# A change to a kernel

A Trainium2 kernel in Tile for eight cores. Each change is traced through the code before it is run; then its result is given, and at the end why.

## The inputs

From the reference program:

~~~python
kernel_name = 'mk_adaln_d1_jaxref_r8_888ff4'
~~~

The reference program's inputs, by name, type and shape, before any split over the cores:

~~~text
L0_attn_x: bfloat16 [1, 2048, 256]
L0_attn_rms_w: bfloat16 [256]
L0_attn_wq: bfloat16 [256, 256]
L0_attn_wk: bfloat16 [256, 64]
L0_attn_wv: bfloat16 [256, 64]
L0_attn_wo: bfloat16 [256, 256]
L0_ffn_gate_weight: bfloat16 [16, 256]
L0_ffn_e_score_correction_bias: bfloat16 [16]
L0_ffn_gate_w: bfloat16 [16, 128, 256]
L0_ffn_up_w: bfloat16 [16, 128, 256]
L0_ffn_down_w: bfloat16 [16, 256, 128]
L0_ffn_sh_gate_w: bfloat16 [256, 256]
L0_ffn_sh_up_w: bfloat16 [256, 256]
L0_ffn_sh_down_w: bfloat16 [256, 256]
L0_c: bfloat16 [1, 256]
L0_wmod: bfloat16 [256, 1536]
~~~

## The kernel

This version passes the check below.

~~~python
import ml_dtypes
import numpy as np
import concourse.bass as bass
from concourse import mybir
from concourse.libnrt import PhysicalAddress, get_dma_mask_from_physical
A = mybir.AluOpType
F = mybir.ActivationFunctionType
X = mybir.AxisListType.X
BF = mybir.dt.bfloat16
F32 = mybir.dt.float32
HF = mybir.dt.float16
AX8 = ("core_a", "core_b", "hbm")
NEG = -1e30
CFG = {'acp': ['V', 'V'], 'x2c': ['V', 'A'], 'dg': ['V', 'V'], 'h': ['V', 'A'], 'r2': ['A', 'P'], 'wdir': [(0, 0), (0, 1), (0, 2), (0, 3), (1, 0), (1, 1)], 'wpool': [(0, 6), (0, 7), (0, 8), (1, 1), (1, 2), (1, 8)]}
LAST = 1
ORDER = """
max:0 wpc rs2c modq modb gs kr pws pwsc trigA xid:1 red:0:3 xid:0 vaug red:0:1 red:0:0 score:0 gate red:0:2 qh:1:0 qh:1:1 sub:0:1 natdg sub:0:3 exp:0:1 spin:8
spin:0 sub:0:2 exp:0:3 sub:0:0 spin:3 exp:0:2 spin:2 max:1 exp:0:0 pack red:1:3 spin:14 gab packc red:1:0
spin:1 pv:0:1 gbc red:1:2 pv:0:2 trigB pv:0:3 pv:0:0 red:1:1 woG score:1 recip:0 at:0 sub:1:3 sub:1:1 exp:1:3
atr:0 sub:1:0 acp:0 exp:1:1 sub:1:2 waitA aout:0 dsh exp:1:0 pv:1:3 bn:0 pv:1:1 spin:7 exp:1:2 aggr:0 spin:17
pv:1:0 x2c:0 r2:0 pv:1:2 shw spin:16 recip:1 spin:4 table dg:0 spin:20 at:1 z2:0 h2:0:0 waitB atr:1 acp:1
spin:5 h2:0:1 aout:1 logits:0 gu:0:0 bn:1 tanh:0 rsc:0 R:0:0 gu:0:1 aggr:1 R:0:1 R:0:2 silu:0:0 vadd:1 nm:1
R:0:4 R:0:3 r2:1 gu:0:2 x2c:1 R:0:5 R:0:6 uc:0:0 gu:0:7 R:0:7 dg:1 silu:0:1 act:0:0 R:0:8 silu:0:2 R:0:9 z2:1
spin:22 uc:0:1 R:0:10 gu:0:5 h2:1:0 h2:1:1 act:0:1 R:0:11 silu:0:7 down:0:0 R:0:12 silu:0:5 logits:1 R:0:13
gu:1:5 tanh:1 uc:0:7 R:1:0 rsc:1 uc:0:2 wtr:0 gu:1:7 R:1:1 act:0:7 R:1:2 wcp:0 silu:1:5 R:1:3 R:1:4 uc:0:5
gu:0:3 R:1:5 act:0:2 silu:1:7 R:1:6 uc:1:5 R:1:7 gu:1:2 silu:0:3 R:1:8 act:0:5 R:1:9 uc:1:7 w:0 gu:0:6 R:1:10
silu:1:2 R:1:11 act:1:7 uc:0:3 gu:1:3 R:1:12 uc:1:2 R:1:13 silu:0:6 act:1:5 wtr:1 gu:1:6 silu:1:3 wcp:1 uc:0:6
act:1:2 act:1:3 gu:0:8 silu:1:6 gu:0:4 uc:1:6 act:0:6 silu:0:8 w:1 gu:1:4 act:1:6 silu:0:4 act:0:8 uc:0:4
gu:1:0 act:0:3 silu:1:4 gu:1:8 act:1:4 silu:1:0 act:0:4 wei:0:2 gu:1:1 wei:0:3 silu:1:8 wei:0:7 act:1:0
down:0:3 uc:1:8 wei:0:1 down:0:2 silu:1:1 wei:0:4 wei:0:8 down:0:1 wei:0:5 act:1:1 down:0:7 wei:0:6 down:0:4
down:0:8 down:0:5 act:1:8 down:0:6 down:1:0 wei:1:3 fin:0 wei:1:2 wei:1:7 down:1:3 wei:1:5 wei:1:6 down:1:7
wei:1:1 wei:1:4 down:1:5 down:1:2 down:1:6 wei:1:8 down:1:4 down:1:1 down:1:8 fin:1
"""
def input_shard_spec():
    return {
        "L0_ffn_gate_w": (AX8, None, None),
        "L0_ffn_up_w": (AX8, None, None),
        "L0_ffn_down_w": (AX8, None, None),
        "L0_ffn_sh_gate_w": (AX8, None),
        "L0_ffn_sh_up_w": (AX8, None),
        "L0_ffn_sh_down_w": (AX8, None),
    }
def _tables():
    d = np.arange(16)
    inv = 1.0 / 10000.0 ** (np.arange(0, 16, 2) / 16.0)
    sgn = np.where(d % 2 == 0, -1.0, 1.0)
    rope = np.zeros((8, 128, 896), np.float32)
    mask = np.zeros((8, 128, 288 + 512), np.float32)
    i = np.arange(32)[:, None]
    for c in range(8):
        pos = 256 * c - 64 + np.arange(320)
        ang = np.maximum(pos, 0)[None, :] * inv[d // 2][:, None]
        cos, sin = np.cos(ang), np.sin(ang) * sgn[:, None]
        q = np.concatenate([0.25 * cos[:, 64:], -0.25 * sin[:, 64:]], 0)
        rope[c, :, 0:256] = np.tile(q, (4, 1))
        rope[c, :, 256:576] = np.tile(cos, (8, 1))
        rope[c, :, 576:896] = np.tile(np.concatenate([sin, -sin], 0), (4, 1))
        jj = np.arange(96)[None, :]
        for v in range(3):
            ok = (jj >= i) & (jj <= i + 64)
            if c == 0 and v < 2:
                ok = ok & (jj >= 64 - 32 * v)
            mask[c, :, 96 * v : 96 * v + 96] = np.tile(np.where(ok, 0.0, NEG), (4, 1))
        j = np.arange(128)[None, :]
        for v in range(2):
            for t in range(2):
                qi = 32 * t + i
                ok = (j >= qi) & (j <= qi + 64)
                if c == 0 and v == 0:
                    ok = ok & (j >= 64)
                o = 288 + (v * 2 + t) * 128
                mask[c, :, o : o + 128] = np.tile(np.where(ok, 0.0, NEG), (4, 1))
    ident = np.eye(128, dtype=np.float32)
    onehot = np.tile(np.eye(32, dtype=np.float32), (4, 4))
    const = np.concatenate([ident, onehot], 1)
    b = ml_dtypes.bfloat16
    return rope.astype(np.float16), mask.astype(b), const.astype(b)
def kernel(tc, ins, outs):
    nc = tc.nc
    S, V, G, T, SP = nc.scalar, nc.vector, nc.gpsimd, nc.tensor, nc.sync
    x_d = ins["L0_attn_x"][0]
    out = outs[0]
    rope_np, mask_np, const_np = _tables()
    rope_d = nc.inline_tensor(rope_np, name="rope_t")
    mask_d = nc.inline_tensor(mask_np, name="mask_t")
    const_d = nc.inline_tensor(const_np, name="const_t")
    with (
        tc.sbuf_pool(name="sb", bufs=1) as sb,
        tc.sbuf_pool(name="wk", bufs=3) as wk,
        tc.psum_pool(name="ps", bufs=8) as ps,
        tc.tile_pool(name="dr", bufs=1, space=bass.MemoryType.DRAM) as dr,
    ):
        def bank(name, dt=F32):
            return ps.tile([128, 512 if dt == F32 else 1024], dt, name=name, tag="bk")
        def sbt(shape, dt, name):
            return sb.tile(shape, dt, name=name)
        warm = sbt([128, 512], BF, "warm")
        G.memset(warm[:], 0.0)
        epsln = sbt([128, 2], F32, "epsln")
        G.memset(epsln[:, 0:1], 1e-5)
        G.memset(epsln[:, 1:2], 1e-6)
        mhalf = sbt([128, 1], F32, "mhalf")
        G.memset(mhalf[:], -0.5)
        onesm = sbt([128, 128], BF, "onesm")
        G.memset(onesm[:], 1.0 / 256.0)
        xh = sbt([128, 256], BF, "xh")
        G.memset(xh[64:128, :], 0.0)
        gs8 = sbt([128, 2, 8], F32, "gs8")
        G.memset(gs8[:], NEG)
        vaug = sbt([128, 4, 4, 17], HF, "vaug")
        G.memset(vaug[:], 1.0)
        S.preload_act_table_set("natural_log_exp_and_others")
        xt = sbt([128, 2, 256], BF, "xt")
        const = sbt([128, 256], BF, "const")
        crt = sbt([128, 2], BF, "crt")
        rmt = sbt([128, 2], BF, "rmt")
        gwn = sbt([32, 128], BF, "gwn")
        wmod = sbt([128, 2, 1536], BF, "wmod")
        wm_d = ins["L0_wmod"].rearrange("(c p) n -> p c n", p=128)
        natg = sbt([128, 2, 256], BF, "natg")
        natu = sbt([128, 2, 256], BF, "natu")
        natd = sbt([128, 2, 2, 128], BF, "natd")
        nats = sbt([96, 256], BF, "nats")
        wq = sbt([128, 2, 256], BF, "wq")
        wkb = sbt([128, 2, 64], BF, "wkb")
        wvb = sbt([128, 2, 64], BF, "wvb")
        wo = sbt([128, 2, 256], BF, "wo")
        rope = sbt([128, 896], HF, "rope")
        mask = sbt([128, 800], BF, "mask")
        biasb = sbt([128, 16], BF, "biasb")
        for arm in tc.SwitchCoreId([mybir.EngineType.SP], n=128):
            rank = arm.logical % 8
            halo = (rank + 7) % 8 * 256 + 192
            SP.dma_start(out=xt[:], in_=x_d[rank * 256 : rank * 256 + 256, :].rearrange("(t p) f -> p t f", p=128))
            SP.dma_start(out=crt[:], in_=ins["L0_c"].rearrange("o (c p) -> p (o c)", p=128))
            SP.dma_start(out=xh[0:64, :], in_=x_d[halo : halo + 64, :])
            SP.dma_start(out=wmod[:, :, 0:512], in_=wm_d[:, :, 0:512])
            SP.dma_start(out=const[:], in_=const_d[:])
            SP.dma_start(out=rmt[:], in_=ins["L0_attn_rms_w"].rearrange("(c p) -> p c", p=128))
            SP.dma_start(out=wkb[:], in_=ins["L0_attn_wk"].rearrange("(c p) n -> p c n", p=128))
            SP.dma_start(out=wq[:], in_=ins["L0_attn_wq"].rearrange("(c p) n -> p c n", p=128))
            SP.dma_start(out=rope[:], in_=rope_d[rank : rank + 1].rearrange("o p w -> (o p) w"))
            SP.dma_start(out=wvb[:], in_=ins["L0_attn_wv"].rearrange("(c p) n -> p c n", p=128))
            SP.dma_start(out=natg[:], in_=ins["L0_ffn_gate_w"].rearrange("n f h -> f n h"))
            SP.dma_start(out=natu[:], in_=ins["L0_ffn_up_w"].rearrange("n f h -> f n h"))
            SP.dma_start(out=mask[:], in_=mask_d[rank : rank + 1].rearrange("o p w -> (o p) w"))
            SP.dma_start(out=wmod[:, :, 512:1536], in_=wm_d[:, :, 512:1536])
            SP.dma_start(out=gwn[:], in_=ins["L0_ffn_gate_weight"].rearrange("n (c p) -> (n c) p", p=128))
            SP.dma_start(out=nats[0:32, :], in_=ins["L0_ffn_sh_gate_w"][:])
            SP.dma_start(out=nats[32:64, :], in_=ins["L0_ffn_sh_up_w"][:])
            SP.dma_start(out=nats[64:96, :], in_=ins["L0_ffn_sh_down_w"][:])
        SP.dma_start(out=natd[:], in_=ins["L0_ffn_down_w"].rearrange("n (c p) f -> p n c f", p=128))
        SP.dma_start(out=wo[:], in_=ins["L0_attn_wo"].rearrange("(c p) n -> p c n", p=128))
        SP.dma_start(
            out=biasb[:], in_=ins["L0_ffn_e_score_correction_bias"][:].partition_broadcast(128)
        )
        ident = const[:, 0:128]
        idh = sbt([128, 128], HF, "idh")
        onehot = const[:, 128:256]
        wpkA = sbt([128, 1216], BF, "wpkA")
        wpkB = sbt([128, 512], BF, "wpkB")
        wallA = sbt([128, 8, 1216], BF, "wallA")
        wallB = sbt([128, 8, 512], BF, "wallB")
        fin = [sbt([128, 256], BF, f"fin{t}") for t in range(2)]
        every = [sbt([128, 8, 256], BF, f"every{t}") for t in range(2)]
        with tc.collective(
            replica_groups=[list(range(8))],
            shared_outs=[wallA[:], wallB[:], every[0][:], every[1][:]],
            sems=4,
        ) as cc, tc.manual_schedule(
            engines={mybir.EngineType.PE, mybir.EngineType.Activation, mybir.EngineType.DVE, mybir.EngineType.Pool}
        ):
            wps = bank("wps")
            def spin(k, n=256):
                for _ in range(k):
                    T.matmul(wps[:, 0:n], lhsT=warm[:, 0:128], rhs=warm[:, 0:n], start=True, stop=True)
            spin(12)
            ec = sbt([128, 2], F32, "ec")
            cs = sbt([128, 2], HF, "cs")
            S.activation(out=ec[:], in_=crt[:], func=F.Exp, scale=-1.0)
            S.activation(out=ec[:], in_=ec[:], func=F.Ln, bias=1.0)
            S.activation(out=ec[:], in_=ec[:], func=F.Exp, scale=-1.0)
            for c in range(2):
                S.mul(cs[:, c : c + 1], crt[:, c : c + 1], ec[:, c : c + 1])
            modp = bank("modp")
            for k, j in enumerate((0, 1, 2, 3)):
                for c in range(2):
                    T.matmul(modp[:, k : k + 1], lhsT=wmod[:, c, j * 128 : j * 128 + 128], rhs=cs[:, c : c + 1], start=c == 0, stop=c == 1)
            spin(1, 128)
            st = sbt([128, 3, 6], F32, "st")
            mv = sbt([128, 3, 2], F32, "mv")
            for k, src in enumerate((xt[:, 0, :], xt[:, 1, :], xh[:])):
                V.bn_stats(out=st[:, k, :], in_=src)
            for k in range(3):
                V.bn_aggr(out=mv[:, k, :], in_=st[:, k, :])
            rstd = sbt([128, 3], F32, "rstd")
            S.activation(out=rstd[:], in_=mv[:, :, 1], func=F.Ln, bias=epsln[:, 0:1])
            S.activation(out=rstd[:], in_=rstd[:], func=F.Exp, scale=-0.5)
            xc = sbt([128, 3, 256], HF, "xc")
            dg = sbt([128, 3, 128], HF, "dg")
            for k, src in enumerate((xt[:, 0, :], xt[:, 1, :], xh[:])):
                V.tensor_scalar(out=xc[:, k, :], in0=src, scalar1=mv[:, k, 0:1], scalar2=None, op0=A.subtract)
            for k in range(3):
                V.tensor_scalar(out=dg[:, k, :], in0=ident, scalar1=rstd[:, k : k + 1], scalar2=None, op0=A.mult)
            moda = sbt([128, 2, 2], F32, "moda")
            modr = sbt([128, 2, 2], F32, "modr")
            S.copy(out=moda[:, 0, :], in_=modp[:, 0:2])
            S.activation(out=moda[:, 1, :], in_=modp[:, 2:4], func=F.Copy, bias=1.0)
            G.tensor_tensor(out=modr[:], in0=moda[:], in1=rmt[:].unsqueeze(1).broadcast_to([128, 2, 2]), op=A.mult)
            wqA = sbt([128, 4, 2, 4, 2, 16], HF, "wqA")
            wkA = sbt([128, 2, 2, 4, 2, 16], HF, "wkA")
            wks = wkb[:].rearrange("p c (g d) -> p (c g) d", g=4)
            wkd = wkA[:].rearrange("p a c g u d -> p a u (c g) d")
            for a in range(2):
                G.tensor_copy(out=wkd[:, a, a], in_=wks)
                for e in range(2):
                    G.tensor_copy(out=wkd[:, a, 1 - a, :, e::2], in_=wks[:, :, 1 - e :: 2])
            wqs = wq[:].rearrange("p c (g r d) -> p r (c g) d", g=4, r=4)
            wqd = wqA[:].rearrange("p r c g s d -> p s r (c g) d")
            G.tensor_copy(out=wqd[:, 0], in_=wqs)
            G.tensor_copy(out=idh[:], in_=ident)
            biasp = sbt([128, 16], F32, "biasp")
            zT = [bank(f"zT{c}") for c in range(2)]
            zS = [bank(f"zS{c}") for c in range(2)]
            for z, c in ((zT, 1), (zS, 0), (zT, 0), (zS, 1)):
                if True:
                    cc_ = slice(c * 128, c * 128 + 128)
                    T.matmul(z[c][:, 64:192], lhsT=xc[:, 0, cc_], rhs=dg[:, 0, :], start=True, stop=True)
                    T.matmul(z[c][:, 192:320], lhsT=xc[:, 1, cc_], rhs=dg[:, 1, :], start=True, stop=True)
                    T.matmul(z[c][:, 0:64], lhsT=xc[:, 2, cc_], rhs=dg[:, 2, 0:64], start=True, stop=True)
            hT = sbt([128, 2, 320], HF, "hT")
            sq = sbt([128, 2, 320], BF, "sq")
            for c in range(2):
                S.activation(out=sq[:, c, :], in_=zS[c][:, 0:320], func=F.Square, scale=moda[:, 1, c : c + 1], bias=moda[:, 0, c : c + 1])
                V.tensor_scalar(out=hT[:, 1 - c, :], in0=zT[1 - c][:, 0:320], scalar1=modr[:, 1, 1 - c : 2 - c], scalar2=modr[:, 0, 1 - c : 2 - c], op0=A.mult, op1=A.add)
            V.tensor_copy(out=wqd[:, 1], in_=wqs)
            kps = [bank("kA"), bank("kB")]
            qps = [bank("q0"), bank("q1")]
            msp = bank("msp")
            def kmm(s, c):
                T.matmul(kps[s][:, 0:320], lhsT=wkA[:, s, c].rearrange("p g u d -> p (g u d)"), rhs=hT[:, c, :], start=c == 1, stop=c == 0)
            def qmm(r):
                for c in range(2):
                    T.matmul(qps[r // 2][:, (r % 2) * 256 : (r % 2) * 256 + 256], lhsT=wqA[:, r, c].rearrange("p g s d -> p (g s d)"), rhs=hT[:, c, 64:320], start=c == 0, stop=c == 1)
            spin(2)
            kmm(0, 1)
            kmm(1, 1)
            T.matmul(msp[:, 0:320], lhsT=onesm[:], rhs=sq[:, 0, :], start=True, stop=False)
            kmm(0, 0)
            T.matmul(msp[:, 0:320], lhsT=onesm[:], rhs=sq[:, 1, :], start=False, stop=True)
            kmm(1, 0)
            qmm(2)
            qmm(3)
            qmm(0)
            qmm(1)
            pw0 = bank("pw0", BF)
            for h, nat in ((0, natg), (1, natu)):
                for n in range(2):
                    for c in range(2):
                        o = 512 * h + (n * 2 + c) * 128
                        T.transpose(pw0[:, o : o + 128], nat[:, n, c * 128 : c * 128 + 128], ident)
            vps = bank("vp")
            for b in range(4):
                for c in range(2):
                    T.matmul(vps[:, 256 + b : 257 + b], lhsT=sq[:, c, 64 * b : 64 * b + 128], rhs=onesm[:, 0:1], start=c == 0, stop=c == 1)
            for b in range(4):
                for c in range(2):
                    T.matmul(vps[:, b * 64 : b * 64 + 64], lhsT=hT[:, c, 64 * b : 64 * b + 128], rhs=wvb[:, c, :], start=c == 0, stop=c == 1)
            lnms = sbt([128, 320], F32, "lnms")
            rs2 = sbt([128, 320], HF, "rs2")
            S.activation(out=lnms[:, 0:192], in_=msp[:, 0:192], func=F.Ln, bias=epsln[:, 1:2])
            S.activation(out=rs2[:, 0:192], in_=lnms[:, 0:192], func=F.Exp, scale=-0.5)
            q1s = sbt([128, 512], HF, "q1s")
            S.copy(out=q1s[:], in_=qps[1][:])
            S.activation(out=lnms[:, 192:320], in_=msp[:, 192:320], func=F.Ln, bias=epsln[:, 1:2])
            S.activation(out=rs2[:, 192:320], in_=lnms[:, 192:320], func=F.Exp, scale=-0.5)
            rs2c = sbt([128, 4], F32, "rs2c")
            def op_wpc():
                S.copy(out=wpkA[:, 0:1024], in_=pw0[:, 0:1024])
            def op_rs2c():
                S.activation(out=rs2c[:], in_=vps[:, 256:260], func=F.Ln, bias=epsln[:, 1:2])
                S.activation(out=rs2c[:], in_=rs2c[:], func=F.Exp, scale=-0.5)
            k1 = sbt([128, 320], HF, "k1")
            k2 = sbt([128, 320], HF, "k2")
            khat = sbt([128, 320], HF, "khat")
            qtab = sbt([128, 256], HF, "qtab")
            def kpart(lo, hi):
                V.tensor_tensor(out=k1[:, lo:hi], in0=kps[0][:, lo:hi], in1=rope[:, 256 + lo : 256 + hi], op=A.mult)
                V.tensor_tensor(out=k2[:, lo:hi], in0=kps[1][:, lo:hi], in1=rope[:, 576 + lo : 576 + hi], op=A.mult)
            def kadd(lo, hi):
                V.tensor_tensor(out=k1[:, lo:hi], in0=k1[:, lo:hi], in1=k2[:, lo:hi], op=A.add)
            def krms(lo, hi):
                V.tensor_tensor(out=khat[:, lo:hi], in0=k1[:, lo:hi], in1=rs2[:, lo:hi], op=A.mult)
            def qtb(t):
                V.tensor_tensor(out=qtab[:, t * 128 : t * 128 + 128], in0=rope[:, t * 128 : t * 128 + 128], in1=rs2[:, 64 + t * 128 : 192 + t * 128], op=A.mult)
            qhat = sbt([128, 8, 4, 32], HF, "qhat")
            def op_qh(t, h):
                cs_ = slice(4 * t, 4 * t + 4)
                if True:
                    srcq = (qps[0], q1s)[h]
                    V.tensor_tensor(
                        out=qhat[:, cs_, 2 * h : 2 * h + 2, :].rearrange("p c r q -> p r c q"),
                        in0=srcq[:].rearrange("p (r c q) -> p r c q", r=2, c=8)[:, :, cs_],
                        in1=qtab[:].rearrange("p (c q) -> p c q", c=8)[:, cs_].unsqueeze(1).broadcast_to([128, 2, 4, 32]),
                        op=A.mult,
                    )
            def op_vaug():
                V.tensor_tensor(
                    out=vaug[:, :, :, 0:16], in0=vps[:, 0:256].rearrange("p (b g d) -> p b g d", b=4, g=4),
                    in1=rs2c[:].unsqueeze(2).unsqueeze(3).broadcast_to([128, 4, 4, 16]), op=A.mult,
                )
            kpart(0, 192)
            kpart(192, 320)
            qtb(0)
            kadd(0, 192)
            op_qh(0, 0)
            krms(0, 192)
            op_qh(0, 1)
            def op_kr():
                kadd(192, 320)
                qtb(1)
                krms(192, 320)
            modb = sbt([128, 8], F32, "modb")
            cbp = sbt([128, 2], F32, "cbp")
            gs = sbt([128, 2, 2], F32, "gs")
            gm = sbt([128, 2, 2], F32, "gm")
            gcol = sbt([128, 2, 2], F32, "gcol")
            gch = sbt([128, 2, 2], HF, "gch")
            modc = modb[:].rearrange("p (a b) -> p a b", a=4)[:, 0::3]
            B_ = {}
            def op_modq():
                modq = bank("modq")
                for k in range(8):
                    for c in range(2):
                        T.matmul(modq[:, k : k + 1], lhsT=wmod[:, c, (4 + k) * 128 : (5 + k) * 128], rhs=cs[:, c : c + 1], start=c == 0, stop=c == 1)
                B_["modq"] = modq
            def op_modb():
                modq = B_["modq"]
                S.copy(out=modb[:], in_=modq[:, 0:8])
            def op_gs():
                G.tensor_scalar(out=cbp[:], in0=modb[:, 4:6], scalar1=1.0, scalar2=None, op0=A.add)
                G.tensor_scalar(out=gs[:], in0=modc, scalar1=0.0, scalar2=0.5, op0=A.is_ge, op1=A.subtract)
                G.tensor_scalar(out=gm[:], in0=modc, scalar1=-1.0, scalar2=0.25, op0=A.mult, op1=A.max)
                G.tensor_scalar(out=biasp[:], in0=biasb[:], scalar1=0.5, scalar2=None, op0=A.add)
            def op_gate():
                V.tensor_tensor(out=gm[:], in0=gm[:], in1=modc, op=A.max)
                V.scalar_tensor_tensor(out=gcol[:], in0=gm[:], scalar=2.0, in1=gs[:], op0=A.mult, op1=A.mult)
                G.tensor_copy(out=gch[:], in_=gcol[:])
            natdg = sbt([128, 2, 2, 128], BF, "natdg")
            def op_natdg():
              for c in range(2):
                G.tensor_scalar(out=natdg[:, :, c, :], in0=natd[:, :, c, :], scalar1=gcol[:, 1, c : c + 1], scalar2=None, op0=A.mult)
            gwT = sbt([128, 2, 16], BF, "gwT")
            wincA = []
            def op_pws():
                pws = bank("pws", BF)
                for c in range(2):
                    T.transpose(pws[:, c * 96 : c * 96 + 96], nats[0:96, c * 128 : c * 128 + 128], const[0:96, 0:96])
                T.transpose(pws[:, 256:288], gwn[:], const[0:32, 0:32])
                B_["pws"] = pws
            def op_pwsc():
                pws = B_["pws"]
                S.copy(out=wpkA[:, 1024:1216], in_=pws[:, 0:192])
                S.copy(out=gwT[:], in_=pws[:, 256:288].rearrange("p (n c) -> p c n", c=2))
            def op_trigA():
                wincA.append(cc.remote_dma_broadcast_einops(wallA[:], wpkA[:], remote_sem=cc.sems[0], repeat="R p f -> S p R f"))
            gabS = sbt([128, 512], HF, "gabS")
            gbc = gabS[:, 256:512]
            woG = sbt([128, 2, 256], HF, "woG")
            wincB = []
            def op_gab():
                B_["gab"] = gab = bank("gab")
                for k in range(4):
                    T.matmul(gab[:, k * 128 : k * 128 + 128], lhsT=gch[:, k // 2, k % 2 : k % 2 + 1].broadcast_to([128, 128]), rhs=idh[:], start=True, stop=True)
            def op_woG():
                G.tensor_tensor(out=woG[:], in0=wo[:], in1=gabS[:, 0:256].unsqueeze(1).broadcast_to([128, 2, 256]), op=A.mult)
            def op_gbc():
                S.copy(out=gabS[:], in_=B_["gab"][:])
            def op_pack():
                B_["pw1"] = pw1 = bank("pw1", BF)
                for n in range(2):
                    for c in range(2):
                        o = (n * 2 + c) * 128
                        T.transpose(pw1[:, o : o + 128], natdg[:, n, c, :], ident)
            def op_packc():
                S.copy(out=wpkB[:], in_=B_["pw1"][:, 0:512])
            def op_trigB():
                wincB.append(cc.remote_dma_broadcast_einops(wallB[:], wpkB[:], remote_sem=cc.sems[3], repeat="R p f -> S p R f"))
            def op_waitA():
                cc.wait_inc(cc.sems[0], wincA[0], acquire=[wallA[:]])
            def op_waitB():
                cc.wait_inc(cc.sems[3], wincB[0], acquire=[wallB[:]])
            def op_table():
                S.preload_act_table_set("silu_and_others")
            negm = sbt([128, 8, 4], BF, "negm")
            mb = {}
            def op_max(t):
                gg = range(4)
                mb.update({(t, g): bank(f"mx{t}{g}") for g in gg})
                for ci in range(4):
                    c32 = 4 * t + ci
                    v = min(c32, 2)
                    for g in gg:
                        rows = slice(32 * g, 32 * g + 32)
                        T.matmul(
                            mb[t, g][:, ci * 96 : ci * 96 + 96],
                            lhsT=qhat[rows, c32].rearrange("p r q -> p (r q)"),
                            rhs=khat[rows, 32 * c32 : 32 * c32 + 96],
                            start=ci == 0, stop=False, skip_group_check=True, tile_position=(32 * g, 0),
                        )
                    for g in gg:
                        rows = slice(32 * g, 32 * g + 32)
                        T.matmul(
                            mb[t, g][:, ci * 96 : ci * 96 + 96],
                            lhsT=onehot[rows, :], rhs=mask[rows, 96 * v : 96 * v + 96],
                            start=False, stop=True, skip_group_check=True, tile_position=(32 * g, 0),
                        )
            def op_red(t, g):
                V.tensor_reduce(out=negm[:, 4 * t : 4 * t + 4, g], in_=mb[t, g][:, 0:384].rearrange("p (c k) -> p c k", c=4), axis=X, op=A.max, negate=True)
            sp = {}
            def op_score(t):
                gg = range(4)
                for g in gg:
                    sp[t, g] = bank(f"sc{t}{g}")
                for cj in range(2):
                    c64 = 2 * t + cj
                    for g in gg:
                        rows = slice(32 * g, 32 * g + 32)
                        T.matmul(
                            sp[t, g][:, cj * 256 : cj * 256 + 256],
                            lhsT=khat[rows, 64 * c64 : 64 * c64 + 128],
                            rhs=qhat[rows, 2 * c64 : 2 * c64 + 2].rearrange("p u r q -> p r u q"),
                            start=cj == 0, stop=False, skip_group_check=True, tile_position=(32 * g, 0),
                        )
                    for u in range(2):
                        o = 288 + (min(c64, 1) * 2 + u) * 128
                        for g in gg:
                            rows = slice(32 * g, 32 * g + 32)
                            T.matmul(
                                sp[t, g][:, cj * 256 : cj * 256 + 256].rearrange("p (r u q) -> p u r q", u=2, q=32)[:, u],
                                lhsT=mask[rows, o : o + 128], rhs=onehot[rows, :],
                                start=False, stop=False, skip_group_check=True, tile_position=(32 * g, 0),
                            )
            pts = {}
            def op_sub(t, g):
                for cj in range(2):
                    for u in range(2):
                        c32 = 4 * t + 2 * cj + u
                        T.matmul(
                            sp[t, g][:, cj * 256 : cj * 256 + 256].rearrange("p (r u q) -> p u r q", u=2, q=32)[:, u],
                            lhsT=negm[:, c32, g : g + 1].broadcast_to([128, 128]), rhs=ident,
                            start=False, stop=True, skip_group_check=True,
                        )
            def op_exp(t, g):
                pts[t, g] = wk.tile([128, 2, 4, 64], HF, name=f"pt{g}", bufs=2)
                S.activation(out=pts[t, g][:].rearrange("p c r q -> p (c r q)"), in_=sp[t, g][:], func=F.Exp)
            x2 = {}
            pvb = {}
            def op_pv(t, g):
                if t not in pvb:
                    pvb[t] = bank(f"pv{t}")
                for r in range(4):
                    for cj in range(2):
                        T.matmul(
                            pvb[t][64 * cj : 64 * cj + 64, (g * 4 + r) * 17 : (g * 4 + r) * 17 + 17],
                            lhsT=pts[t, g][:, cj, r, :], rhs=vaug[:, 2 * t + cj, g, :],
                            start=True, stop=True, skip_group_check=True, tile_position=(0, 64 * cj),
                        )
            def two(shape, dt, name):
                return [sbt(shape, dt, f"{name}{t}") for t in range(2)]
            rden, at, aT = two([128, 16], F32, "rden"), two([128, 16, 16], HF, "at"), two([128, 2, 128], HF, "aT")
            st2, mv2, r2 = two([128, 6], F32, "st2"), two([128, 2], F32, "mv2"), two([128, 1], F32, "r2")
            nmu, x2c, dg2 = two([128, 1], F32, "nmu"), two([128, 256], HF, "x2c"), two([128, 128], HF, "dg2")
            h2T = two([128, 2, 128], HF, "h2T")
            def op_recip(t):
                V.reciprocal(out=rden[t][:], in_=pvb[t][:, 0:272].rearrange("p (h d) -> p h d", d=17)[:, :, 16])
            def op_at(t):
                pvv = pvb[t][:, 0:272].rearrange("p (h d) -> p h d", d=17)
                V.tensor_tensor(out=at[t][:], in0=pvv[:, :, 0:16], in1=rden[t][:].unsqueeze(2).broadcast_to([128, 16, 16]), op=A.mult)
            def op_atr(t):
                B_["atp", t] = atp = bank(f"atp{t}", HF)
                atf = at[t][:].rearrange("p h d -> p (h d)")
                for c in range(2):
                    T.transpose(atp[:, c * 128 : c * 128 + 128], atf[:, c * 128 : c * 128 + 128], idh[:])
            def op_acp(t):
                dst, src = aT[t][:].rearrange("p c q -> p (c q)"), B_["atp", t][:, 0:256]
                if CFG["acp"][t] == "A":
                    S.copy(out=dst, in_=src)
                else:
                    V.tensor_copy(out=dst, in_=src)
            def op_xid(t):
                x2[t] = bank(f"x2_{t}")
                if t == 1:
                    T.matmul(x2[t][:, 256:512], lhsT=warm[:, 0:128], rhs=warm[:, 0:256], start=True, stop=False, skip_group_check=True)
                T.matmul(x2[t][:, 0:256], lhsT=ident, rhs=xt[:, t, :], start=True, stop=False, skip_group_check=True)
            def op_spin(k):
                T.matmul(x2[1][:, 256:512], lhsT=warm[:, 0:128], rhs=warm[:, 0:256], start=False, stop=True, skip_group_check=True)
            def op_aout(t):
                for c in range(2):
                    T.matmul(x2[t][:, 0:256], lhsT=aT[t][:, c, :], rhs=woG[:, c, :], start=False, stop=c == 1, skip_group_check=True)
            def op_bn(t):
                V.bn_stats(out=st2[t][:], in_=x2[t][:, 0:256])
            def op_aggr(t):
                V.bn_aggr(out=mv2[t][:], in_=st2[t][:])
            def op_vadd(t):
                V.tensor_scalar(out=r2[t][:], in0=mv2[t][:, 1:2], scalar1=1e-5, scalar2=None, op0=A.add)
            def op_r2(t):
                if CFG["r2"][t] == "P":
                    G.tensor_tensor(out=r2[t][:], in0=r2[t][:], in1=mhalf[:], op=A.pow)
                else:
                    S.activation(out=r2[t][:], in_=mv2[t][:, 1:2], func=F.Ln, bias=epsln[:, 0:1])
                    S.activation(out=r2[t][:], in_=r2[t][:], func=F.Exp, scale=-0.5)
            def op_nm(t):
                V.tensor_scalar(out=nmu[t][:], in0=mv2[t][:, 0:1], scalar1=-1.0, scalar2=None, op0=A.mult)
            def op_x2c(t):
                if CFG["x2c"][t] == "A":
                    S.activation(out=x2c[t][:], in_=x2[t][:, 0:256], func=F.Identity, bias=nmu[t][:])
                else:
                    V.tensor_scalar(out=x2c[t][:], in0=x2[t][:, 0:256], scalar1=mv2[t][:, 0:1], scalar2=None, op0=A.subtract)
            def op_dg(t):
                if CFG["dg"][t] == "A":
                    S.mul(dg2[t][:], ident, r2[t][:])
                else:
                    V.tensor_scalar(out=dg2[t][:], in0=ident, scalar1=r2[t][:], scalar2=None, op0=A.mult)
            z2p = {}
            def op_z2(t):
                split = CFG["h"][t] == "A"
                z0 = bank(f"z2p{t}")
                z2p[t, 0] = z0[:, 0:128]
                z2p[t, 1] = bank(f"z2q{t}")[:, 0:128] if split else z0[:, 128:256]
                for c in range(2):
                    T.matmul(z2p[t, c], lhsT=x2c[t][:, c * 128 : c * 128 + 128], rhs=dg2[t][:], start=True, stop=True)
            def op_h2(t, c):
                if c == 1 and CFG["h"][t] == "A":
                    S.activation(out=h2T[t][:, c, :], in_=z2p[t, c], func=F.Identity, scale=cbp[:, c : c + 1], bias=modb[:, 2 + c : 3 + c])
                else:
                    V.tensor_scalar(out=h2T[t][:, c, :], in0=z2p[t, c], scalar1=cbp[:, c : c + 1], scalar2=modb[:, 2 + c : 3 + c], op0=A.mult, op1=A.add)
            wbs = sbt([128, 2, 16, 128], BF, "wbs")
            lgp = {}
            def op_logits(t):
                lgp[t] = bank(f"lgp{t}")
                for c in range(2):
                    T.matmul(lgp[t][:, 0:16], lhsT=h2T[t][:, c, :], rhs=gwT[:, c, :], start=c == 0, stop=c == 1)
            rops, wgts = {}, {}
            def op_rsc(t):
                G.tensor_scalar(out=rops[t][0][:], in0=rops[t][1][:], scalar1=0.5, scalar2=0.5, op0=A.mult, op1=A.add)
            def op_R(t, i):
                rops[t][2][i]()
            def op_tanh(t):
                def f(n, name):
                    return sbt([128, n], F32, f"{name}{t}")
                th, sc, sfc, mx, sm, g1, g2 = f(16, "th"), f(16, "sc"), f(16, "sfc"), f(8, "mx"), f(8, "sm"), f(4, "g1"), f(4, "g2")
                top, pen, msk, t4, sel, den = f(8, "top"), f(4, "pen"), f(16, "msk"), f(8, "t4"), f(16, "sel"), f(1, "den")
                wgt = sbt([128, 16], BF, f"wgt{t}")
                S.activation(out=th[:], in_=lgp[t][:, 0:16], func=F.Tanh, scale=0.5)
                wgts[t] = wgt
                pr = sfc[:].rearrange("p (g a e) -> p (g a) e", g=4, a=2)
                mxv = mx[:].rearrange("p (g a) -> p g a", a=2)
                smv = sm[:].rearrange("p (g a) -> p g a", a=2)
                g4 = gs8[:, t, 0:4]
                rops[t] = sc, th, [
                    lambda: V.scalar_tensor_tensor(out=sfc[:], in0=th[:], scalar=0.5, in1=biasp[:], op0=A.mult, op1=A.add),
                    lambda: V.tensor_tensor(out=mx[:], in0=pr[:, :, 0], in1=pr[:, :, 1], op=A.max),
                    lambda: V.tensor_tensor(out=sm[:], in0=pr[:, :, 0], in1=pr[:, :, 1], op=A.add),
                    lambda: V.tensor_tensor(out=g1[:], in0=mxv[:, :, 0], in1=mxv[:, :, 1], op=A.add),
                    lambda: V.tensor_tensor(out=g2[:], in0=smv[:, :, 0], in1=smv[:, :, 1], op=A.max),
                    lambda: V.tensor_tensor(out=g4, in0=g1[:], in1=g2[:], op=A.max),
                    lambda: V.max(out=top[:], in_=gs8[:, t, :]),
                    lambda: V.tensor_scalar(out=pen[:], in0=g4, scalar1=top[:, 1:2], scalar2=NEG, op0=A.is_lt, op1=A.mult),
                    lambda: V.tensor_tensor(
                        out=msk[:].rearrange("p (g e) -> p g e", g=4), in0=sfc[:].rearrange("p (g e) -> p g e", g=4),
                        in1=pen[:].unsqueeze(2).broadcast_to([128, 4, 4]), op=A.add,
                    ),
                    lambda: V.max(out=t4[:], in_=msk[:]),
                    lambda: V.scalar_tensor_tensor(out=sel[:], in0=msk[:], scalar=t4[:, 3:4], in1=sc[:], op0=A.is_ge, op1=A.mult, accum_out=den[:]),
                    lambda: V.tensor_scalar(out=den[:], in0=den[:], scalar1=1e-20, scalar2=None, op0=A.add),
                    lambda: V.reciprocal(out=den[:], in_=den[:]),
                    lambda: V.tensor_scalar(out=wgt[:], in0=sel[:], scalar1=den[:], scalar2=2.5, op0=A.mult, op1=A.mult),
                ]
            wscr = [dr.tile([16, 128], BF, name=f"wscr{t}") for t in range(2)]
            def op_wtr(t):
                B_["wt", t] = bank(f"wtp{t}", BF)
                T.transpose(B_["wt", t][0:16, 0:128], wgts[t][:], ident)
            def op_wcp(t):
                wT = sbt([16, 128], BF, f"wT{t}")
                V.tensor_copy(out=wT[:], in_=B_["wt", t][0:16, 0:128])
                SP.dma_start(out=wscr[t][:], in_=wT[:])
            def op_w(t):
                SP.dma_start(
                    out=wbs[:, t].rearrange("p n k -> p (n k)"),
                    in_=wscr[t][:].rearrange("n k -> (n k)").partition_broadcast(128),
                )
            def op_wb(t, q):
                B_["wb", t, q] = wb = bank(f"wb{t}{q}")
                for k in range(4):
                    e = 4 * q + k
                    T.matmul(wb[:, k * 128 : k * 128 + 128], lhsT=wgts[t][:, e : e + 1].broadcast_to([128, 128]), rhs=ident, start=True, stop=True)
            def op_wbc(t, q):
                S.copy(out=wbs[:, t, 4 * q : 4 * q + 4].rearrange("p n k -> p (n k)"), in_=B_["wb", t, q][:])
            shw = sbt([128, 2, 2, 256], BF, "shw")
            dsh = sbt([128, 2, 256], BF, "dsh")
            NP = 9
            def op_shw():
                for c in range(2):
                    G.tensor_copy(
                        out=shw[:, :, c, :].rearrange("p k (r f) -> p k r f", r=8),
                        in_=wallA[:, :, 1024 + c * 96 : 1024 + c * 96 + 64].rearrange("p r (k f) -> p k r f", k=2),
                    )
            def op_dsh():
                for e in range(2):
                    G.tensor_tensor(
                        out=dsh[:, e, :].rearrange("p (r f) -> p r f", r=8), in0=wallA[:, :, 1024 + e * 96 + 64 : 1024 + e * 96 + 96],
                        in1=gbc.rearrange("p (r f) -> p r f", r=8), op=A.mult,
                    )
            def wslice(p, kind, e, c):
                if p == 0:
                    return shw[:, kind, c, 128 * e : 128 * e + 128]
                o = kind * 512 + (e * 2 + c) * 128
                return wallA[:, p - 1, o : o + 128]
            def dslice(p, e):
                if p == 0:
                    return dsh[:, e, :]
                return wallB[:, p - 1, e * 256 : e * 256 + 256]
            act = [sbt([128, NP, 256], BF, f"act{t}") for t in range(2)]
            acw = [sbt([128, NP, 256], BF, f"acw{t}") for t in range(2)]
            gu = {}
            def op_gu(t, p):
                bk = gu[t, p] = bank(f"gu{t}{p}")
                for kind in range(2):
                    for e in range(2):
                        o = (2 * kind + e) * 128
                        for c in range(2):
                            T.matmul(bk[:, o : o + 128], lhsT=wslice(p, kind, e, c), rhs=h2T[t][:, c, :], start=c == 0, stop=c == 1)
            s_, u_ = {}, {}
            def op_silu(t, p):
                s_[t, p] = wk.tile([128, 256], BF, name="s_", bufs=6)
                S.activation(out=s_[t, p][:], in_=gu[t, p][:, 0:256], func=F.Silu)
            def op_uc(t, p):
                u_[t, p] = wk.tile([128, 256], BF, name="u_", bufs=6)
                S.copy(out=u_[t, p][:], in_=gu[t, p][:, 256:512])
            def op_act(t, p):
                if (t, p) in u_:
                    G.tensor_tensor(out=act[t][:, p, :], in0=u_[t, p][:], in1=s_[t, p][:], op=A.mult)
                else:
                    V.tensor_tensor(out=act[t][:, p, :], in0=gu[t, p][:, 256:512], in1=s_[t, p][:], op=A.mult)
            def op_wei(t, p):
                q, k = (p - 1) // 2, (2 * p - 2) % 4
                e3 = "p (e k) -> p e k"
                direct = (t, q) in CFG["wdir"] and ("wb", t, q) in B_
                if direct:
                    w = B_["wb", t, q][:, k * 128 : k * 128 + 256].rearrange(e3, e=2)
                else:
                    w = wbs[:, t, 2 * p - 2 : 2 * p, :]
                eng = G if (t, p) in CFG["wpool"] and not direct else V
                eng.tensor_tensor(out=acw[t][:, p, :].rearrange(e3, e=2), in0=act[t][:, p, :].rearrange(e3, e=2), in1=w, op=A.mult)
            def op_down(t, p):
                a = act[t] if p == 0 else acw[t]
                for e in range(2):
                    T.matmul(x2[t][:, 0:256], lhsT=a[:, p, e * 128 : e * 128 + 128], rhs=dslice(p, e), start=False, stop=e == 1, skip_group_check=True)
            incs = []
            def fin_to_rank0(t):
                S.copy(out=every[t][:, 0, :], in_=x2[t][:, 0:256])
                dst_t = out[0].rearrange("(r t p) f -> t p r f", r=8, t=2)
                for arm in tc.SwitchCoreId([mybir.EngineType.Pool, mybir.EngineType.SP], n=256):
                    pa, rank = arm.pa, arm.logical % 8
                    chip = [PhysicalAddress.from_rid_pnc(pa.rid, c, pa.node_id) for c in range(8)]
                    by_rank = {a.to_logical() % 8: a for a in chip}
                    dst = by_rank[0]
                    masks = {r: get_dma_mask_from_physical(a.phys, dst.phys) for r, a in by_rank.items()}
                    total = sum(masks[r].bit_count() for r in range(1, 8))
                    for u in (1 - LAST, LAST):
                        if rank:
                            cc.remote_dma(
                                every[u][:, rank, :], every[u][:, 0, :], remote_sem=cc.sems[1 + u],
                                pid=dst.pnc, routing_id=dst.rid, dma_engine_mask=masks[rank],
                            )
                        else:
                            cc.wait_inc(cc.sems[1 + u], total, acquire=[every[u][:]])
                            SP.dma_start(out=dst_t[u], in_=every[u][:])
            def op_fin(t):
                if t == LAST:
                    return fin_to_rank0(t)
                S.copy(out=every[t][:, 0, :], in_=x2[t][:, 0:256])
            table = {k[3:]: f for k, f in locals().items() if k.startswith("op_")}
            for item in ORDER.split():
                name, *args = item.split(":")
                if name == "flush":
                    flush()
                else:
                    table[name](*map(int, args))
~~~

## The check

Each version is built for the chip and then run in the instruction-level simulator with its race detector on. The run must end, and the outputs must be finite and agree with the reference within bounds. A version can fail by a data race, a semaphore race, a deadlock, NaN or inf, wrong values, a read of memory that it has not written, or a refusal by the build. The simulator fills memory that was never written with NaN and refuses most reads of bytes that still belong to an earlier tile. Tile gives a tile its slot at its first write; tiles of one tag take their slots in the order in which the code first writes them, while other ready work may be reordered; a deadlock over slots is found when the kernel is built.

## Change 1, to the kernel above

~~~diff
--- before.py
+++ after.py
@@ -11,25 +11,26 @@
 HF = mybir.dt.float16
 AX8 = ("core_a", "core_b", "hbm")
 NEG = -1e30
-CFG = {'acp': ['V', 'V'], 'x2c': ['V', 'A'], 'dg': ['V', 'V'], 'h': ['V', 'A'], 'r2': ['A', 'P'], 'wdir': [(0, 0), (0, 1), (0, 2), (0, 3), (1, 0), (1, 1)], 'wpool': [(0, 6), (0, 7), (0, 8), (1, 1), (1, 2), (1, 8)]}
-LAST = 1
+CFG = {'acp': ['A', 'V'], 'x2c': ['V', 'V'], 'dg': ['V', 'V'], 'h': ['V', 'A'], 'r2': ['P', 'P'], 'wdir': [(0, 1), (1, 0), (1, 2)], 'wpool': [(0, 2), (0, 3), (0, 5), (1, 2), (1, 6), (1, 7), (1, 8)]}
+LAST = 0
 ORDER = """
-max:0 wpc rs2c modq modb gs kr pws pwsc trigA xid:1 red:0:3 xid:0 vaug red:0:1 red:0:0 score:0 gate red:0:2 qh:1:0 qh:1:1 sub:0:1 natdg sub:0:3 exp:0:1 spin:8
-spin:0 sub:0:2 exp:0:3 sub:0:0 spin:3 exp:0:2 spin:2 max:1 exp:0:0 pack red:1:3 spin:14 gab packc red:1:0
-spin:1 pv:0:1 gbc red:1:2 pv:0:2 trigB pv:0:3 pv:0:0 red:1:1 woG score:1 recip:0 at:0 sub:1:3 sub:1:1 exp:1:3
-atr:0 sub:1:0 acp:0 exp:1:1 sub:1:2 waitA aout:0 dsh exp:1:0 pv:1:3 bn:0 pv:1:1 spin:7 exp:1:2 aggr:0 spin:17
-pv:1:0 x2c:0 r2:0 pv:1:2 shw spin:16 recip:1 spin:4 table dg:0 spin:20 at:1 z2:0 h2:0:0 waitB atr:1 acp:1
-spin:5 h2:0:1 aout:1 logits:0 gu:0:0 bn:1 tanh:0 rsc:0 R:0:0 gu:0:1 aggr:1 R:0:1 R:0:2 silu:0:0 vadd:1 nm:1
-R:0:4 R:0:3 r2:1 gu:0:2 x2c:1 R:0:5 R:0:6 uc:0:0 gu:0:7 R:0:7 dg:1 silu:0:1 act:0:0 R:0:8 silu:0:2 R:0:9 z2:1
-spin:22 uc:0:1 R:0:10 gu:0:5 h2:1:0 h2:1:1 act:0:1 R:0:11 silu:0:7 down:0:0 R:0:12 silu:0:5 logits:1 R:0:13
-gu:1:5 tanh:1 uc:0:7 R:1:0 rsc:1 uc:0:2 wtr:0 gu:1:7 R:1:1 act:0:7 R:1:2 wcp:0 silu:1:5 R:1:3 R:1:4 uc:0:5
-gu:0:3 R:1:5 act:0:2 silu:1:7 R:1:6 uc:1:5 R:1:7 gu:1:2 silu:0:3 R:1:8 act:0:5 R:1:9 uc:1:7 w:0 gu:0:6 R:1:10
-silu:1:2 R:1:11 act:1:7 uc:0:3 gu:1:3 R:1:12 uc:1:2 R:1:13 silu:0:6 act:1:5 wtr:1 gu:1:6 silu:1:3 wcp:1 uc:0:6
-act:1:2 act:1:3 gu:0:8 silu:1:6 gu:0:4 uc:1:6 act:0:6 silu:0:8 w:1 gu:1:4 act:1:6 silu:0:4 act:0:8 uc:0:4
-gu:1:0 act:0:3 silu:1:4 gu:1:8 act:1:4 silu:1:0 act:0:4 wei:0:2 gu:1:1 wei:0:3 silu:1:8 wei:0:7 act:1:0
-down:0:3 uc:1:8 wei:0:1 down:0:2 silu:1:1 wei:0:4 wei:0:8 down:0:1 wei:0:5 act:1:1 down:0:7 wei:0:6 down:0:4
-down:0:8 down:0:5 act:1:8 down:0:6 down:1:0 wei:1:3 fin:0 wei:1:2 wei:1:7 down:1:3 wei:1:5 wei:1:6 down:1:7
-wei:1:1 wei:1:4 down:1:5 down:1:2 down:1:6 wei:1:8 down:1:4 down:1:1 down:1:8 fin:1
+kr qh:1:0 rs2c max:0 qh:1:1 wpc vaug pws red:0:1 xid:1 modq pwsc red:0:0 xid:0 modb trigA red:0:2 gs score:0
+red:0:3 sub:0:2 sub:0:3 gate exp:0:2 sub:0:1 sub:0:0 exp:0:3 natdg pv:0:2 gab exp:0:1 pv:0:3 exp:0:0 spin:3
+pv:0:1 gbc pv:0:0 max:1 recip:0 woG at:0 spin:0 spin:15 red:1:3 spin:8 atr:0 pack red:1:1 acp:0 spin:18
+spin:23 packc red:1:2 aout:0 bn:0 trigB score:1 red:1:0 sub:1:2 aggr:0 vadd:0 sub:1:0 x2c:0 r2:0 exp:1:2
+spin:13 spin:10 spin:20 exp:1:0 sub:1:1 dg:0 sub:1:3 waitA exp:1:1 z2:0 dsh pv:1:0 h2:0:0 spin:9 exp:1:3
+pv:1:1 h2:0:1 pv:1:2 table pv:1:3 gu:0:4 shw recip:1 at:1 gu:0:3 waitB atr:1 silu:0:4 logits:0 gu:0:0 acp:1
+silu:0:3 act:0:4 tanh:0 aout:1 rsc:0 act:0:3 silu:0:0 gu:0:7 bn:1 gu:0:8 act:0:0 silu:0:7 aggr:1 R:0:0 gu:0:6
+vadd:1 act:0:7 silu:0:8 r2:1 R:0:1 x2c:1 down:0:0 uc:0:8 gu:0:5 silu:0:6 R:0:3 dg:1 act:0:8 R:0:2 uc:0:6 z2:1
+R:0:4 gu:0:2 silu:0:5 R:0:5 h2:1:0 act:0:6 h2:1:1 R:0:6 gu:0:1 uc:0:5 R:0:7 silu:0:2 R:0:8 logits:1 act:0:5
+gu:1:1 R:0:9 silu:0:1 act:0:2 tanh:1 uc:0:1 gu:1:8 R:0:10 rsc:1 R:1:0 silu:1:1 R:0:11 R:1:2 act:0:1 R:1:1
+gu:1:2 R:0:12 R:1:4 R:1:3 silu:1:8 R:0:13 R:1:5 act:1:1 wtr:0 uc:1:8 gu:1:3 wcp:0 silu:1:2 R:1:6 act:1:8 R:1:7
+gu:1:5 uc:1:2 R:1:8 silu:1:3 R:1:9 act:1:2 gu:1:4 R:1:10 silu:1:5 R:1:11 uc:1:3 w:0 gu:1:7 act:1:5 silu:1:4
+act:1:3 R:1:12 gu:1:6 uc:1:4 R:1:13 silu:1:7 act:1:4 wb:1:2 silu:1:6 act:1:7 wb:1:3 wei:1:5 wb:1:1 wbc:1:3
+gu:1:0 act:1:6 wbc:1:1 wei:1:6 down:1:5 wei:1:7 wb:1:0 silu:1:0 wei:1:4 down:1:6 wei:1:8 wei:1:3 uc:1:0
+down:1:7 wei:1:1 down:1:4 act:1:0 down:1:3 wei:1:2 down:1:1 down:1:2 wei:0:1 wei:0:5 down:1:0 wei:0:4 down:1:8
+wei:0:7 wei:0:6 wei:0:2 down:0:4 wei:0:8 fin:1 down:0:5 down:0:8 wei:0:3 down:0:2 down:0:1 down:0:7 down:0:3
+down:0:6 fin:0
 """
 def input_shard_spec():
     return {
~~~

### Trace

1. Hunks in diff order.
   - `CFG`: `acp` for t=0 moves to ScalarE. `x2c` for t=1 moves to VectorE. `r2` for t=0 moves to GpSimd. `wdir` and `wpool` change, which selects engine and operand in `op_wei`.
   - `LAST`: 1 to 0, touching `every[0]`, `every[1]`, `cc.sems[1]`, `cc.sems[2]`.
   - `ORDER`: rewritten. `nm:1`, `wtr:1`, `wcp:1`, `w:1` and most `uc:0:*` go. `vadd:0`, `wb:1:0..3`, `wbc:1:1` and `wbc:1:3` come. This touches tags `bk` (8 PSUM banks), `s_` and `u_` (6 slots), and `pt{g}` (2 slots).

2. Bank count before and through attention. When `ORDER` starts, `kA`/`kB` were consumed by both `kpart` calls, `q1` went to `q1s`, and `msp` went to `lnms`. Live banks are `q0`, `pw0`, `vp`: 3.
   - `kr qh:1:0` retires `q0` (2). `max:0` adds four (6). `wpc` and `vaug` retire `pw0` and `vp` (4).
   - `pws` 5, `red:0:1` 4, `xid:1` 5, `modq` 6, `pwsc` 5, `red:0:0` 4, `xid:0` 5, `modb` 4, `red:0:2` 3.
   - `score:0` 7, with `mx03` still open; `red:0:3` 6. Two exps bring 4, `pv:0:2` 5, `gab` 6, two more exps 4, `gbc` 3.
   - `max:1` 7, `at:0` 6, `red:1:3` 5, `atr:0` 6, `pack` 7, `red:1:1` 6, `acp:0` 5, `packc` 4, `red:1:2` 3.
   - `score:1` 7, `red:1:0` 6.
   The peak is 7 of 8.

3. Bank count in the expert part. After `exp:1:1` 3 are live, `z2:0` 4 (one bank, `h[0]` is 'V'), `pv:1:0` 5, `exp:1:3` 4, `h2:0:1` 3.
   - `gu:0:4` 4, `gu:0:3` 5, `at:1` 4 (the order is `recip:1 at:1 gu:0:3`), `atr:1` 5, `logits:0` 6, `gu:0:0` 7, `acp:1` 6, `act:0:4` 5, `tanh:0` 4.
   - Middle: at `z2:1` (split, two banks) there are `x2_0`, `x2_1`, `gu05` plus two, so 5; `gu:0:2` makes 6. Around `gu:1:1` the set is `x2` twice, `gu02`, `gu01`, `lgp1`, `gu11`: 6.
   - Late: `wb:1:2` 5, `act:1:7` 4, `wb:1:3` 5, `wb:1:1` 6, `wbc:1:3` 5, `gu:1:0` 6, then it falls.
   No ninth live bank is ever asked for, so a slot deadlock does not follow.

4. Slots of `s_` and `u_`. Each `act` follows its `silu` within a few items. For example `silu:0:8 … silu:0:6 act:0:8 silu:0:5 act:0:6` holds two or three. The late group `silu:1:5`, `silu:1:3`, `silu:1:4`, `silu:1:7` stays below six. `pt{g}` has exactly two tiles for its two slots. Closed.

5. Is `r2` legal and fed for t=0? `G.tensor_tensor(out=r2[t][:], in0=r2[t][:], in1=mhalf[:], op=A.pow)` reads `r2[0]` first. The new `vadd:0` writes it with `mv2 + 1e-5`, and the order is `aggr:0 vadd:0 sub:1:0 x2c:0 r2:0`. Without `vadd:0` this would read unwritten bytes; it is there. Operands are SBUF, so the GpSimd ban on PSUM is respected. `dg:0` follows. For t=1: `aggr:1 … vadd:1 … r2:1 … dg:1 … z2:1`.

6. Does dropping `nm:1` leave `nmu[1]` read? Only the 'A' branch of `op_x2c` uses `bias=nmu[t][:]`. `CFG["x2c"]` is now 'V','V', and the other branch takes `mv2[t][:, 0:1]`. Nothing reads `nmu`.

7. `acp:0` on ScalarE: `S.copy` reads half-precision data from PSUM into SBUF. The Trainium skill's PSUM page allows ScalarE reads of any dtype at element alignment. The last `Exp` is `exp:1:3`, before `table`; afterwards ScalarE runs Silu, Tanh, Identity and Copy. `r2` no longer needs Ln/Exp. No activation function loses its table.

8. Routing weights for t=1. `w:1` is gone; who fills `wbs[:,1]`?
   - `wb:1:q` multiplies a broadcast `wgts[1]` column by `ident`, giving `wgt[n,e]` on every partition. All four come after `R:1:13`. Each bank receives four `start=True, stop=True` products on disjoint columns with no later accumulation, so the clearing of bits described in the PSUM page does no harm.
   - p=1,2 have q=0 and p=5,6 have q=2. `(1,0)` and `(1,2)` are in `wdir`, and `B_` holds both before `wei:1:1` and `wei:1:5`. They read PSUM on VectorE: `G if … and not direct else V` keeps `(1,2)` and `(1,6)` off GpSimd.
   - p=3,4 have q=1 and read `wbs[:,1,4:8]` after `wbc:1:1`. p=7,8 have q=3 and read `wbs[:,1,12:16]` after `wbc:1:3`.
   `wbs[:,1,0:4]` and `[8:12]` stay unwritten and unread. For p=6, k=10%4=2 selects columns 256:512, experts 10 and 11: correct. Each direct instruction has one PSUM input only.

9. Weights for t=0: `(0,1)` is in `wdir` but no `wb:0:1` runs, so `direct` is false and `wbs[:,0]` is read. `wtr:0` follows `R:0:13`, `wcp:0` writes `wscr[0]`, and `w:0` reads it; Tile tracks both DMAs. Every `wei:0:*` comes after `w:0`.

10. Without `uc`, does `act` have its data? `act:0:4`, `0:3`, `0:0`, `0:7`, `0:2` and `act:1:1`, `1:5`, `1:7`, `1:6` take the VectorE branch from `gu` in PSUM. The others, such as `uc:0:8 … act:0:8` and `uc:1:0 … act:1:0`, have `u_` first. All 18 `silu` and `act` items appear once.
    The R chains: `R:1:2` before `R:1:1`, and `R:1:4` before `R:1:3`, touch independent pairs (`sm`→`g2`, `mx`→`g1`). `rsc` precedes `R:*:10`.

11. Remote data. `wpc` and `pwsc` precede `trigA`; `natdg`, `pack`, `packc` precede `trigB`; `trigB` precedes `waitA`. Every core therefore issues both sends before either wait. `dsh`, `shw` and every `gu` come after `waitA`. `waitB` precedes `down:0:4` and all other `dslice` reads with p>0; `down:0:0` uses `dsh`. `gbc` precedes `dsh`.

12. Accumulation in `x2`. `xid:1` comes before the first `spin`. Its second `start=True` clears the bank's bits, the next spin overwrites columns 256:512 with zeros, and columns 0:256 keep their bits. `bn` and `x2c` come before the matching `down`. `down:1` runs 5,6,7,4,3,1,2,0,8 before `fin:1`; `down:0` runs 0, then 4,5,8,2,1,7,3,6 before `fin:0`. No expert is lost or doubled.

13. `LAST = 0`: `fin:1` copies `x2[1]` to `every[1]` only. `fin:0` copies `every[0]`, then loops `u in (1, 0)`. Senders use `cc.sems[1 + u]`, and rank 0 waits on the same index with the same `total`. Semaphores 1 and 2 stay distinct, with 0 and 3 for the weights, and `dst_t[u]` pairs with `every[u]`. Both copies precede the sends.

14. Weighing. No fault was found on a printed line. The riskiest new access is the mixed `wbs`/PSUM weight read for t=1, closed by `wbc:1:1`, `wbc:1:3` and the `direct` test. Next is `r2:0`, closed by `vadd:0`. The forecast is a pass; what remains is builder behaviour not printed.

Verdict before the run: it passes the check (chance of passing: 92 in 100).

### Result

The version passed the check.

## Why change 1 passed

A near version read memory that it had not written, or went out of bounds:

~~~text
concourse.bass_interp.WorkerFailure: Worker process crashed during simulation: 1 (exit code 1), 2 (exit code 1), 3 (exit code 1), 4 (exit code 1), 5 (exit code 1), 6 (exit code 1), 7 (exit code 1), 8 (exit code 1)
Worker 1 raised RuntimeError: Attempt to read data for sbuf tensor qtab_2607 (id: 58) accessed memory that's uninitialized
(The other workers' errors are in this exception's `raised`, and on stderr.)
~~~

From that version to this one:

~~~diff
--- before.py
+++ after.py
@@ -15,6 +15,6 @@
 LAST = 0
 ORDER = """
-qh:1:0 rs2c max:0 qh:1:1 wpc vaug pws red:0:1 xid:1 modq pwsc red:0:0 xid:0 modb trigA red:0:2 gs score:0
-red:0:3 sub:0:2 kr sub:0:3 gate exp:0:2 sub:0:1 sub:0:0 exp:0:3 natdg pv:0:2 gab exp:0:1 pv:0:3 exp:0:0 spin:3
+kr qh:1:0 rs2c max:0 qh:1:1 wpc vaug pws red:0:1 xid:1 modq pwsc red:0:0 xid:0 modb trigA red:0:2 gs score:0
+red:0:3 sub:0:2 sub:0:3 gate exp:0:2 sub:0:1 sub:0:0 exp:0:3 natdg pv:0:2 gab exp:0:1 pv:0:3 exp:0:0 spin:3
 pv:0:1 gbc pv:0:0 max:1 recip:0 woG at:0 spin:0 spin:15 red:1:3 spin:8 atr:0 pack red:1:1 acp:0 spin:18
 spin:23 packc red:1:2 aout:0 bn:0 trigB score:1 red:1:0 sub:1:2 aggr:0 vadd:0 sub:1:0 x2c:0 r2:0 exp:1:2
~~~

The near version broke at the second half of `qtab`. Before `ORDER` starts, only `qtb(0)` has run, and it writes columns 0:128. Columns 128:256 are written by `qtb(1)`, which runs inside `op_kr`. `op_qh(1, h)` takes `cs_` = 4:8 of eight 32-column chunks, so it reads exactly columns 128:256.

The order `kr qh:1:0 rs2c max:0 qh:1:1` traces the write before both reads, and Tile can then order them.

The near version has `qh:1:0` and `qh:1:1` in its first line and `kr` only in the second, after `sub:0:2`. Its message names `qtab` as uninitialized. The reader is likely `qh:1:0`, the first of the two; the message gives no instruction. A tracked dependency cannot supply a writer that is traced later.

The deciding rule comes from the code and the message: a read traced before its only writer finds unwritten bytes. The rest of block 0 does not need `kr`: `max:0` and `score:0` read `khat` up to column 192 (32*3+96 and 64*1+128), which `krms(0, 192)` covers. The kernel before the change also placed `kr` ahead of `qh:1:0`. A run of this version on a chip: not run.

The trace in hindsight. The forecast was right. No single step decided it: steps 2 to 13 cleared banks, slots, weights, `r2` and the send order, and those closings agree with the code and the pass. The trace never tests who writes `qtab` columns 128:256. Step 2 mentions `kr qh:1:0` only to retire `q0`, and step 14 names the `wbs` read as riskiest instead.

One count in step 4 is false: "holds two or three". In that excerpt, counted in the order of the list, `s_` never holds more than two tiles, because `act:0:8` stands before `silu:0:5`.

Step 3's running count "`gu:0:3` 5" is false too: `at:1` retires `pv1` before `gu:0:3`, so the count goes 4, 3, 4 and then 5 at `atr:1`. The recounted bank peak is still 7 of 8. Step 7's table claim rests on what `silu_and_others` holds, which is not printed. The pass settles the `vadd:0` and `wb` doubts.

To carry over. When an `ORDER` list is reshuffled, check for each moved operation which column range it reads and that the operation writing that range, such as `kr` for the upper half of `qtab`, stands earlier in the list.
